# A change to a kernel

A Trainium2 kernel in raw Bass. Each change is traced through the code before it is run; then its result is given, and at the end why.

## The inputs

From the reference program:

~~~python
kernel_name = 'mk_decoder_preln_d1_seqx_r8_9c7a1d'
~~~

The reference program's inputs, by name, type and shape:

~~~text
x: float32 [4, 512, 128]
ctx_768: float32 [4, 32, 96]
L0_attn_W_q: float32 [128, 128]
L0_attn_W_dkv: float32 [128, 32]
L0_attn_W_uk: float32 [32, 128]
L0_attn_W_uv: float32 [32, 128]
L0_attn_W_o: float32 [128, 128]
L0_attn_ln_gamma: float32 [32]
L0_attn_ln_beta: float32 [32]
L0_xattn_Wq: float32 [128, 512]
L0_xattn_Wk: float32 [96, 512]
L0_xattn_Wv: float32 [96, 512]
L0_xattn_Wo: float32 [512, 128]
L0_xattn_bo: float32 [128]
L0_ffn_w_gate: float32 [352, 128]
L0_ffn_w_up: float32 [352, 128]
L0_ffn_w_down: float32 [128, 352]
~~~

## The kernel

This version passes the check below. Parts that the changes do not touch are left out, as marked.

~~~python
import concourse.bass as bass
from concourse import mybir
from contextlib import ExitStack
B, S, DM = 4, 512, 128
P = 128
NT = S // P
H, HD = 16, 8
LAT = 32
NG, GH = 4, 4
XH, XD, XK, CW = 8, 64, 32, 96
XI = XH * XD
FF = 352
BLK = 16
FFB = FF // BLK
WALL = 3 * P + 3 * P + FF
R = 4
RX = R + 1
G2 = 2
EPS = 1e-5
SCALE = float(HD) ** -0.5
XSCALE = float(XD) ** -0.5
ROUND = 1.5 * 2.0 ** 22
BIT_DOWN = 1.0 - 2.0 ** -24
GRID = 2.0 ** 22
SIXTH_UP = (1.0 + 2.0 ** -23) / 6.0
NEG = -1.0e30
SPLIT = 6 * HD
Q_PARTS = [0, 1, 2, 0, 1, 0]
K_PARTS = [0, 0, 0, 1, 1, 2]
MX_BANK, PV_BANK = 4, 7
ORDERS = [[(0, 0), (0, 1), (1, 0), (1, 1), (2, 0), (2, 1), (3, 0), (3, 1)],
# ... lines 32 to 34 left out
SUBS = [(b, i, half) for b in range(B) for i, half in ORDERS[b]]
NSUB = len(SUBS)
HH = H // 2
NSTACK = 3
PAIRS = [1, 2, 4, 4]
def before(counts):
    return [sum(counts[:n]) for n in range(len(counts) + 1)]
MAXES = before([2 * PAIRS[i] for _, i, _ in SUBS])
SCORES = before([i + 1 for _, i, _ in SUBS])
FIRST_OF = [min(u for u, (_, _, half) in enumerate(SUBS) if SUBS[u][0] == b and half == h) for b in range(B) for h in range(2)]
LAST_OF = [max(u for u, (_, _, half) in enumerate(SUBS) if SUBS[u][0] == b and half == h) for b in range(B) for h in range(2)]
ROWS = sorted((max(u for u, sub in enumerate(SUBS) if sub[:2] == (b, t)) + 1, t) for b in range(B) for t in range(NT))
ROW_READY, ROW_TILE = [u for u, _ in ROWS], [t for _, t in ROWS]
T = 100
LAST = (B - 1) * NT
SPACE = RX * 3 * P + R * (6 * P + 3 * XH * XK + 3 * FF + 3 * P)
HALF = 64
TWO_MINUS_ONES = -(1.0 + 0xBF80 * 2.0 ** -23)
SUB_AT = [0, 20, 40, 80, 120, 180, 240, 320, 400, 480, 540, 620, 680, 720, 740, 780, 800, 880, 940, 980, 1060, 1080, 1140, 1180, 1200, 1280, 1360, 1420, 1480, 1520, 1560, 1580]
PAIR_AT = {0: [-105], 1: [-105, -85], 2: [-105, -90, -75, -60], 3: [-105, -85, -65, -45]}
MAX_AT = {0: [-104, -103], 1: [-104, -103, -84, -83], 2: [-104, -103, -89, -88, -74, -73, -59, -58], 3: [-104, -103, -84, -83, -64, -63, -44, -43]}
PARTS_AT = {0: [-82, -80], 1: [-62, -60], 2: [-42, -40], 3: [-22, -20]}
TURN_AT = {0: [-78], 1: [-58], 2: [-38], 3: [-18]}
NROWS_AT = {0: [-77], 1: [-57], 2: [-37], 3: [-17]}
PLACE_AT = {0: [-76], 1: [-56], 2: [-36], 3: [-16]}
SCORE_AT = {0: [0], 1: [0, 20], 2: [0, 20, 40], 3: [0, 20, 40, 60]}
EXP_AT = {0: [1], 1: [1, 21], 2: [1, 21, 41], 3: [1, 21, 41, 61]}
VALUE_AT = {0: [30, 34, 40, 41, 42, 43], 1: [50, 54, 60, 61, 62, 63], 2: [70, 74, 80, 81, 82, 83], 3: [90, 94, 100, 101, 102, 103]}
PROJECT_AT = {"stats": 0, "mv": 1, "var": 2, "rstd": 3, "shift": 5, "xn": 20, "xnT_mm": 30, "xnT": 31, "lat_mm": 40, "lat": 41,
              "lat_stats": 80, "lat_mv": 81, "lat_var": 82, "lat_rstd": 83, "lat_shift": 85, "latn": 100, "latT_mm": 130, "latT": 131,
              "rope0": 63, "cos0": 63, "swap0": 63, "sin0": 70, "rope1": 152, "cos1": 152, "swap1": 152, "sin1": 170,
              "sum0": 101, "high0": 111, "rest0": 121, "mid0": 142, "low0": 152, "sum1": 180, "high1": 191,
              "rest1": 192, "mid1": 200, "low1": 201, "store0": 153, "store1": 202, "stacks0": 203, "stacks1": 350,
              "values": 470, "va": 471}
PROJECT_AT_0 = {"stats": -40, "mv": -38, "var": -36, "rstd": -34, "xn": -20, "xnT_mm": 0, "xnT": 1, "lat_mm": 10, "lat": 11,
                "rope0": 12, "cos0": 13, "swap0": 14, "sin0": 24, "lat_stats": 20, "lat_mv": 21, "lat_var": 22,
                "lat_rstd": 23, "latn": 23, "latT_mm": 30, "latT": 31, "rope1": 40, "cos1": 42, "swap1": 44,
                "sin1": 46, "sum0": 41, "high0": 42, "rest0": 45, "mid0": 47, "low0": 50, "sum1": 49, "high1": 50,
                "rest1": 52, "mid1": 53, "low1": 54, "store0": 55, "store1": 56, "stacks0": 57, "stacks1": 58,
                "values": 60, "va": 61, "selq0": 51, "outq0": 51, "selq1": 52, "outq1": 52, "selq2": 53, "outq2": 53, "selq3": 54, "outq3": 54, "selk0": 55, "outk0": 55, "selk1": 56, "outk1": 56, "selk2": 57, "outk2": 57, "selk3": 58, "outk3": 58}
ROW_AT = {"attT_mm": 20, "attT": 21, "o_mm": 40, "x1": 41, "stats2": 42, "mv2": 43, "var2": 50, "rstd2": 51, "xn2T_mm": 90, "xn2T": 91, "sim": 110, "xmax": 111, "xsh": 112, "xexp": 120, "xden": 130,
# ... lines 76 to 80 left out
ROW_AT_END = dict(ROW_AT)
ROW_FIRST = [66, 146, 266, 426, 646, 706, 806, 831, 1086, 1166, 1206, 1231, 1386, 1506, 1586, 1626]
SET_UP_AT = [-328, -318, -308, -298, -288, -278, -268, -258, -228, -218, -208]
WEIGHT_AT = {"va0": -415, "va1": -414, "sorted": -413, "clear": -400, "max": -340, "scale": -338, "recip": -336, "norm": -334,
             "exp": -300, "clamp": -298, "sum": -296, "round": -280, "dq": -278, "bias": -218, "centred": -216, "vwosum": -217, "later": -372, "ones": -413, "nosel": -442, "sel": -417}
START, END = -T * (NG + 1), T * (4 * B + 6)
def decoder_layer(nc, x, ctx_768, L0_attn_W_q, L0_attn_W_dkv, L0_attn_W_uk, L0_attn_W_uv, L0_attn_W_o,
# ... lines 88 to 90 left out
    ALU, ACT, AX = mybir.AluOpType, mybir.ActivationFunctionType, mybir.AxisListType
    parts_dram = nc.dram_tensor("parts_dram", (2, 6, H * HD, S), bf16).ap()
    ctx = ExitStack()
    with ctx:
        def sb(name, shape, dt=f32):
            return ctx.enter_context(nc.sbuf_tensor(name, shape, dt))
        def pb(name, cols=512, dt=f32):
            return ctx.enter_context(nc.psum_tensor(name, [P, cols], dt))
        space = sb("space", [P, SPACE])
        used = {"early": 0, "late": 0}
        def carve(user, shape):
            size = 1
            for d in shape[1:]:
                size *= d
            at = used[user]
            used[user] += size
            assert used[user] <= SPACE
            ap = space[0:shape[0], at:at + size]
            if len(shape) == 3:
                return ap.rearrange("p (a b) -> p a b", a=shape[1])
            if len(shape) == 4:
                return ap.rearrange("p (a b c) -> p a b c", a=shape[1], b=shape[2])
            return ap
        def early(shape):
            return carve("early", shape)
        def late(shape):
            return carve("late", shape)
        def sem(name):
            return ctx.enter_context(nc.semaphore(name))
        wq_in = sb("wq_in", [P, DM])
        wuk_in = sb("wuk_in", [P, DM])
        wq = sb("wq", [P, DM])
        wdkv = sb("wdkv", [P, LAT])
        wuk = sb("wuk", [P, DM])
        wuv = sb("wuv", [P, DM])
        wo = sb("wo", [P, DM])
        gamma = sb("gamma", [LAT, 1])
        beta = sb("beta", [LAT, 1])
        bo = sb("bo", [P, DM])
        cos = sb("cos", [P, S])
        sin = sb("sin", [P, S])
        sel = early([P, 3 * HH // 2 * P]).bitcast(bf16).rearrange("p (s a c m) -> p s a c m", s=2, a=3, c=HH // 2)
        minus = sb("minus", [P, 1])
        context = early([B * XK, CW])
        contextT = early([CW, B * XK])
        kx = early([P, 2, XI // P, B * XK])
        vx = early([P, 2, XI // P, B * XK])
        xwqT = early([P, XI // P, DM])
        xwq = early([P, XI])
        xwk = early([CW, XI])
        xwv = early([CW, XI])
        wraw = early([P, WALL])
        wnorm = early([P, WALL])
        wexp = early([P, WALL])
        xwo = early([P, XI // P, DM])
        wqk = sb("wqk", [P, B, XH, XK])
        vwo = sb("vwo", [P, 2, B, DM])
        vwoc = sb("vwoc", [P, 2, B, DM])
        vwosum = sb("vwosum", [P, 2 * B])
        wscale = sb("wscale", [P, WALL // BLK])
        wrecip = sb("wrecip", [P, WALL // BLK])
        wguT = sb("wguT", [P, 2, FF])
        wdT = sb("wdT", [P, 3, DM])
        ident = sb("ident", [P, P])
        identb = sb("identb", [P, P], bf16)
        centre = sb("centre", [P, P])
        causal = sb("causal", [P, S], bf16)
        later = sb("later", [P, HH // 2, P], bf16)
        summed = sb("summed", [P, 2, S], bf16)
        warm = sb("warm", [P, NT])
        halfneg = sb("halfneg", [P, NT])
        xin = sb("xin", [P, B, NT, DM])
        stats1 = sb("stats1", [P, NT, 6])
        mv1 = sb("mv1", [P, NT, 2])
        rstd1 = sb("rstd1", [P, NT])
        shift1 = sb("shift1", [P, NT])
        var1 = sb("var1", [P, NT])
        xn = sb("xn", [P, NT, DM])
        xnT = sb("xnT", [P, S])
        lat = sb("lat", [P, NT, LAT])
        statsl = sb("statsl", [P, NT, 6])
        mvl = sb("mvl", [P, NT, 2])
        rstdl = sb("rstdl", [P, NT])
        shiftl = sb("shiftl", [P, NT])
        varl = sb("varl", [P, NT])
        latn = sb("latn", [P, NT, LAT])
        latT = sb("latT", [P, S])
        turned = sb("turned", [P, 2, 2, S])
        roped, rest = turned[:, :, 0, :], turned[:, :, 1, :]
        parts = sb("parts", [P, 2, 3, S], bf16)
        qs = sb("qs", [P, NSTACK * HH // 2, S], bf16)
        ks = sb("ks", [P, NSTACK * HH // 2, S], bf16)
        va = sb("va", [P, NT, H, 32])
        rmax = sb("rmax", [P, G2, 2, HH // 2])
        nparts = sb("nparts", [P, G2, 2, 2, HH // 2], bf16)
        nrows = sb("nrows", [2 * HH, G2, P], bf16)
        probs = [sb(f"probs{i}", [P, NT, HH, P]) for i in range(G2)]
        oT = sb("oT", [P, G2, 2 * P])
        rsum = sb("rsum", [P, G2, HH])
        att = sb("att", [P, G2, NT, H, HD])
        attT = late([P, R, P])
        x1 = late([P, RX, DM])
# ... lines 193 to 225 left out
        stp = [st2[:, 0:512], st2[:, 512:1024]]
        mxp = [pb(f"mxp{i}") for i in range(3)]
        pvp = pb("pvp")
        misc = [pb(f"misc{i}") for i in range(2)]
        banks = misc + stp + mxp + [pvp]
        def bank_of(k, side):
            return side if k < B * NT - 2 else MX_BANK + k % 2
        names = """sel_ready first_mm firstq_d firstk_d later_ready vwosum_d centred_d truex_d bias_d shift1_d shiftl_d centre_ready va_ready consts_ready ones_ready cross_ready zeros_ready attn_w_loaded ffn_w_loaded xattn_w_loaded
            w_sorted w_max w_scale w_recip w_norm w_clamp w_exp w_sum w_round w_dq w_tr w_evac
            set_mm set_evac stats1_d mv1_d var1_d rstd1_d xn_d xnT_mm xnT_d lat_mm lat_d statsl_d mvl_d varl_d
            rstdl_d latn_d latT_mm latT_d rope_mm cos_d swapped_d turned_d roped_d high_d rest_d mid_d low_d v_mm va_d
            parts_stored0 parts_stored1 q_half0 q_half1 k_half0 k_half1
            mx_mm rmax_d nhigh_d nlow_d nrows_mm nrows_d nrows_placed0 nrows_placed1 st_mm probs_d pv_mm oT_d
            oTT_mm rsum_d att_d attT_mm attT_d o_mm x1_d stats2_d mv2_d var2_d rstd2_d xn2T_mm xn2T_d
            sim_mm xmax_d xsh_d xexp_d xden_d xrden_d xprob_d xprobT_mm xprobT_d xo_mm x2_d
# ... lines 241 to 246 left out
        def wait(eng, name, value):
            if not isinstance(value, int):
                eng.wait_ge(s[name], value)
                eng.nop(nofuse=True)
            elif value > 0:
                eng.wait_ge(s[name], value)
        def stack_of(b, half):
            return (2 * b + half) % NSTACK * HH // 2
        def key_tile(u, n):
            return SUBS[u][1] if n == 0 else n - 1
        def blocks(ap):
            return ap.rearrange("p (a c) -> p a c", c=BLK)
        def spread(ap, n):
            return ap.unsqueeze(2).to_broadcast([P, ap.shape[1], n])
        def rope_sum(eng, ops, b, side):
            n = 2 * b + side
            wait(eng, "turned_d", n + 1)
            ops.tensor_tensor(roped[:, side, :], turned[:, side, 0, :], turned[:, side, 1, :], ALU.add)\
                .then_inc(s["roped_d"], 1)
        def part_rest(eng, ops, b, side):
            n = 2 * b + side
            wait(eng, "high_d", n + 1)
            ops.tensor_tensor(rest[:, side, :], roped[:, side, :], parts[:, side, 0, :], ALU.subtract)\
                .then_inc(s["rest_d"], 1)
        def part_low(eng, ops, b, side):
            n = 2 * b + side
            wait(eng, "mid_d", n + 1)
            ops.tensor_tensor(parts[:, side, 2, :], rest[:, side, :], parts[:, side, 1, :], ALU.subtract)\
                .then_inc(s["low_d"], 1)
        block = ctx.enter_context(nc.Block())
        def by_tick(steps):
            due = {}
            for tick, step in steps:
                due.setdefault(tick, []).append(step)
            return due
# ... lines 282 to 291 left out
        def _(sp):
            def load_x(b):
                sp.dma_start(xin[:, b, :, :], x[b].rearrange("(t p) n -> p t n", p=P)).then_inc(x_loaded[b], 16)
# ... lines 295 to 308 left out
            def load_stacks(b, half):
# ... lines 310 to 312 left out
                if h < NSTACK:
                    wait(sp, "ones_ready", 2)
                for side, stack in ((0, qs), (1, ks)):
                    wait(sp, "parts_stored" + str(side), 48 * (b + 1))
                    src = parts_dram[side].rearrange("a (d h) n -> (a d) h n", h=H)
# ... lines 318 to 321 left out
            def place_max(u):
                wait(sp, "nrows_d", u + 1)
                b, i, half = SUBS[u]
                c = stack_of(b, half)
                for r in range(2):
                    sp.dma_start(qs[HALF * r + SPLIT:HALF * r + SPLIT + 2, c:c + HH // 2, i * P:(i + 1) * P],
                                 nrows[HH * r:HH * r + HH, u % G2, :]).then_inc(s["nrows_placed" + str(u % 2)], 16)
            def store(k):
                wait(sp, "outr_d", k + 1)
                b, t = k // NT, ROW_TILE[k]
                sp.dma_start(out0[b, t * P:(t + 1) * P, :], outr[:, k % NT, :]).then_inc(stored[k % NT], 16)
# ... lines 333 to 344 left out
                sp.dma_start(wraw[:, at:at + 2 * P].rearrange("p (c k) -> p c k", c=2),
                             src[0:2 * P].rearrange("(c p) k -> p c k", p=P)).then_inc(s["ffn_w_loaded"], 16)
                sp.dma_start(wraw[0:FF - 2 * P, at + 2 * P:at + 3 * P], src[2 * P:FF]).then_inc(s["ffn_w_loaded"], 16)
            sp.dma_start(wraw[:, 6 * P:WALL], L0_ffn_w_down).then_inc(s["ffn_w_loaded"], 16)
            for b in range(1, B):
                load_x(b)
            for tick in range(START, END):
                for n, _ in due_slots["place"].get(tick, ()):
                    place_max(n)
                for b, step in due_batches.get(tick, ()):
                    for side in range(2):
                        if step == f"store{side}":
                            store_parts(b, side)
                    for half in range(2):
                        if step == f"stacks{half}" and b + half > 0:
                            load_stacks(b, half)
                for k, step in due_rows.get(tick, ()):
                    if step == "out":
                        store(k)
            for t in range(NT):
                sp.wait_ge(stored[t], 16 * B)
        @block.gpsimd
        def _(pool):
            g = nc.gpsimd
            g.memset(wuk_in[:, :], 0.0)
            g.memset(wuv[:, :], 0.0)
            g.memset(wraw[:, :], 0.0).then_inc(s["zeros_ready"], 1)
            g.memset(halfneg[:, :], -0.5)
            g.memset(ident[:, :], 0.0)
            g.memset(identb[:, :], 0.0)
            g.memset(causal[:, :], 0.0).then_inc(s["consts_ready"], 1)
            pool.wait_ge(s["consts_ready"], 1)
            for m in (ident, identb):
                g.affine_select(out=m[:, :], in_=m[:, :], compare_op=ALU.not_equal, fill=1.0, base=0,
                                pattern=[[-1, P]], channel_multiplier=1)
            g.affine_select(out=causal[:, S - P:S], in_=causal[:, S - P:S], compare_op=ALU.is_ge, fill=NEG, base=0,
                            pattern=[[-1, P]], channel_multiplier=1)
            g.memset(latT[:, :], 0.0).then_inc(s["consts_ready"], 1)
            pool.wait_ge(s["consts_ready"], 2)
            g.tensor_scalar(centre[:, :], ident[:, :], 1.0 / DM, None, ALU.subtract).then_inc(s["centre_ready"], 1)
            def variance(mv, var, name, sl, n):
                wait(pool, "mv" + name, n + 1)
                g.tensor_scalar(var[:, sl], mv[:, sl, 1], EPS, None, ALU.add).then_inc(s["var" + name], 1)
            def deviation(var, rstd, name, sl, n):
                wait(pool, "var" + name, n + 1)
                g.tensor_tensor(rstd[:, sl], var[:, sl], halfneg[:, sl], ALU.pow).then_inc(s["rstd" + name], 1)
            def max_low(u):
                pool.wait_ge(s["nhigh_d"], u + 1)
                g.tensor_tensor(nparts[:, u % G2, :, 1, :], rmax[:, u % G2, :, :], nparts[:, u % G2, :, 0, :], ALU.subtract)\
                    .then_inc(s["nlow_d"], 1)
            def round_off(norm, expo, sum_name, round_name, n):
                wait(pool, sum_name, n + 1)
                g.tensor_tensor(norm, norm, expo, ALU.subtract).then_inc(s[round_name], 1)
            def scale_back(norm, scale, dst, round_name, dq_name, n):
                wait(pool, round_name, n + 1)
                g.tensor_tensor(blocks(dst), blocks(norm), spread(scale, BLK), ALU.mult).then_inc(s[dq_name], 1)
            def row(k, step):
                r = k % R
                if step == "var2":
                    variance(mv2, var2, "2_d", slice(r, r + 1), k)
                if step == "rstd2":
                    deviation(var2, rstd2, "2_d", slice(r, r + 1), k)
                if step == "xprob":
                    wait(pool, "xrden_d", k + 1)
                    wait(pool, "xprobT_mm", k - R + 1)
                    g.tensor_tensor(xprob[:, r, :].rearrange("p (h k) -> p h k", k=XK), xexp[:, r, :, :],
                                    spread(xrden[:, r, :], XK), ALU.mult).then_inc(s["xprob_d"], 1)
                if step == "var3":
                    wait(pool, "mv3_d", k + 1)
                    g.tensor_scalar(var3[:, r:r + 1], mv3[:, r:r + 1], 1.0 / DM, EPS, ALU.mult, ALU.add)\
                        .then_inc(s["var3_d"], 1)
                if step == "rstd3":
# ... lines 417 to 457 left out
            def weights(step):
                if step == "bias":
# ... lines 460 to 463 left out
                    products = vwo[:, :, :, :].rearrange("p c b n -> p (c b) n")
                    g.tensor_tensor(products, products, bo[:, :].unsqueeze(1).to_broadcast([P, 2 * B, DM]), ALU.add)\
                        .then_inc(s["bias_d"], 1)
                if step == "centred":
# ... lines 468 to 474 left out
                if step == "later":
                    g.memset(later[:, :, :], 0.0).then_inc(s["later_ready"], 1)
                    pool.wait_ge(s["later_ready"], 1)
                    g.affine_select(out=later[:, :, :], in_=later[:, :, :], compare_op=ALU.is_ge, fill=NEG, base=0,
                                    pattern=[[0, HH // 2], [1, P]], channel_multiplier=-1).then_inc(s["later_ready"], 1)
                if step == "clear":
                    g.memset(kx[:, :, :, :], 0.0)
# ... lines 482 to 501 left out
        def _(act):
            def copy(dst, src, scale=1.0):
                return nc.scalar.activation(dst, src, ACT.Copy, scale=scale)
            for dst, src in ((gamma[:, :], L0_attn_ln_gamma.rearrange("(p a) -> p a", a=1)),
# ... lines 506 to 508 left out
            def high_part(b, side):
                n = 2 * b + side
                wait(act, "roped_d", n + 1)
                wait(act, "parts_stored" + str(side), 48 * b)
                if b > 0:
                    act.wait_ge(s["first_mm"], HH // 2 * (side + 1))
                copy(parts[:, side, 0, :], roped[:, side, :]).then_inc(s["high_d"], 1)
            def mid_part(b, side):
                n = 2 * b + side
                wait(act, "rest_d", n + 1)
                copy(parts[:, side, 1, :], rest[:, side, :]).then_inc(s["mid_d"], 1)
            def norm_rows(src, dst, shift, rstd, done):
                for t in range(NT):
                    last = nc.scalar.activation(dst[:, t, :], src[:, t, :], ACT.Identity, bias=shift[:, t:t + 1],
                                                scale=rstd[:, t:t + 1])
                last.then_inc(s[done], 1)
            def project(b, step):
# ... lines 526 to 533 left out
                if step.startswith("outq"):
                    c = int(step[4])
                    act.wait_ge(s["first_mm"], c + 1)
                    copy(qs[:, c, :], banks[MX_BANK + 1 + c % 2][:, :]).then_inc(s["firstq_d"], 1)
                if step == "xnT":
                    act.wait_ge(s["xnT_mm"], b + 1)
# ... lines 540 to 545 left out
                if step == "latT":
                    act.wait_ge(s["latT_mm"], b + 1)
                    wait(act, "v_mm", b)
                    nc.scalar.activation(latT[0:LAT, :], misc[0][0:LAT, :], ACT.Identity, bias=beta[:, :],
                                         scale=gamma[:, :]).then_inc(s["latT_d"], 1)
                for side in range(2):
                    if step == f"swap{side}":
# ... lines 553 to 562 left out
            def values_in(b):
                act.wait_ge(s["v_mm"], b + 1)
                if b == 0:
                    act.wait_ge(s["va_ready"], 2)
                wait(act, "pv_mm", NT * 2 * b)
                copy(va[:, :, :, 0:HD], misc[0][:, :].rearrange("p (t h d) -> p t h d", t=NT, d=HD))\
                    .then_inc(s["va_d"], 1)
# ... lines 570 to 593 left out
            def exp_unit(u, n):
                act.wait_ge(s["st_mm"], SCORES[u] + n + 1)
                if n == 0:
                    wait(act, "pv_mm", u - 1)
                j = key_tile(u, n)
                nc.scalar.activation(probs[u % G2][:, j, :, :].rearrange("p h q -> p (h q)"), st2[:, :], ACT.Exp, scale=SCALE)\
                    .then_inc(s["probs_d"], 1)
            def max_high(u):
                act.wait_ge(s["rmax_d"], MAXES[u + 1])
                wait(act, "nrows_mm", u - 1)
                copy(nparts[:, u % G2, :, 0, :], rmax[:, u % G2, :, :]).then_inc(s["nhigh_d"], 1)
            def max_rows(u):
                act.wait_ge(s["nrows_mm"], u + 1)
                wait(act, "nrows_placed" + str(u % 2), 32 * (u // 2))
                copy(nrows[:, u % G2, :], banks[MX_BANK + 2][0:2 * HH, 0:P // 2].bitcast(bf16)).then_inc(s["nrows_d"], 1)
            def values_out(u):
                act.wait_ge(s["pv_mm"], u + 1)
                wait(act, "oTT_mm", u - 1)
                copy(oT[:, u % G2, :], pvp[:, 0:2 * P]).then_inc(s["oT_d"], 1)
            def row(k, step):
                r = k % R
# ... lines 615 to 654 left out
                if step == "expx":
                    act.wait_ge(s["normx_d"], k + 1)
                    wait(act, "roundx_d", k - R + 1)
                    nc.scalar.activation(expx[:, r, :], normx[:, r, :], ACT.Abs, scale=GRID).then_inc(s["expx_d"], 1)
                if step == "exph":
                    act.wait_ge(s["normh_d"], k + 1)
                    wait(act, "roundh_d", k - R + 1)
                    nc.scalar.activation(exph[:, r, :], tanh[:, r, :], ACT.Abs, scale=GRID).then_inc(s["exph_d"], 1)
                if step == "tanh":
                    act.wait_ge(s["gate_mm"], k + 1)
# ... lines 665 to 667 left out
                if step == "dqhT":
# ... lines 669 to 671 left out
                    copy(dqhT[0:FF - 2 * P, r, 2 * P:3 * P], banks[bank_of(k, 1)][0:FF - 2 * P, 2 * P:3 * P])\
                        .then_inc(s["dqhT_d"], 1)
            act.wait_ge(s["consts_ready"], 1)
            nc.scalar.activation(warm[:, :], halfneg[:, :], ACT.Exp)
            act.wait_ge(s["attn_w_loaded"], 16 * 9)
            act.wait_ge(s["consts_ready"], 2)
            for tick in range(START, END):
                for n, i in due_slots["exp"].get(tick, ()):
# ... lines 680 to 697 left out
        def _(dve):
            v = nc.vector
            def row_stats(src, stats, name, tiles, n, places=None):
                for t, at in zip(tiles, places or tiles):
                    last = v.bn_stats(stats[:, t, :], src[:, at, :])
                last.then_inc(s["stats" + name], 1)
            def row_moments(stats, mv, name, tiles, n):
                wait(dve, "stats" + name, n + 1)
                for t in tiles:
                    last = v.bn_aggr(mv[:, t, :], stats[:, t, :])
                last.then_inc(s["mv" + name], 1)
            def norm_rows(src, dst, mv, rstd, name, tiles, n, done, places=None):
                wait(dve, "rstd" + name, n + 1)
                for t, at in zip(tiles, places or tiles):
                    last = v.tensor_scalar(dst[:, t, :], src[:, at, :], mv[:, t, 0:1], rstd[:, t:t + 1],
                                           ALU.subtract, ALU.mult)
                last.then_inc(s[done], 1)
            def block_max(src, scale, max_name):
                v.tensor_reduce(scale, blocks(src), axis=AX.X, op=ALU.max, apply_absolute_value=True)\
                    .then_inc(s[max_name], 1)
            def block_scale(scale, max_name, scale_name, n):
                wait(dve, max_name, n + 1)
                v.tensor_scalar(scale, scale, SIXTH_UP, 1e-12, ALU.mult, ALU.max).then_inc(s[scale_name], 1)
            def block_recip(scale, recip, scale_name, recip_name, n):
                wait(dve, scale_name, n + 1)
                v.reciprocal(recip, scale).then_inc(s[recip_name], 1)
            def exponent(norm, expo, norm_name, exp_name, n):
                wait(dve, norm_name, n + 1)
                v.tensor_scalar(expo.bitcast(i32), norm.bitcast(i32), 0x7F800000, None, ALU.bitwise_and)\
                    .then_inc(s[exp_name], 1)
            def rounding(expo, exp_name, clamp_name, n):
                wait(dve, exp_name, n + 1)
                v.tensor_scalar(expo, expo, 1.0, ROUND, ALU.max, ALU.mult).then_inc(s[clamp_name], 1)
            def add_rounding(norm, expo, clamp_name, sum_name, n):
                wait(dve, clamp_name, n + 1)
                v.scalar_tensor_tensor(norm, norm, BIT_DOWN, expo, ALU.mult, ALU.add).then_inc(s[sum_name], 1)
            def to_grid(norm, size, size_name, done, n):
                wait(dve, size_name, n + 1)
                v.scalar_tensor_tensor(norm, size, ROUND, norm, ALU.max, ALU.subtract).then_inc(s[done], 1)
            def turn_cos(b, side):
                n = 2 * b + side
                dve.wait_ge(s["rope_mm"], n + 1)
                wait(dve, "low_d", n - 1)
                v.tensor_tensor(turned[:, side, 0, :], banks[MX_BANK][:, :], cos[:, :], ALU.mult)\
                    .then_inc(s["cos_d"], 1)
            def turn_sin(b, side):
                n = 2 * b + side
                dve.wait_ge(s["swapped_d"], n + 1)
                v.tensor_tensor(turned[:, side, 1, :], turned[:, side, 1, :], sin[:, :], ALU.mult)\
                    .then_inc(s["turned_d"], 1)
# ... lines 748 to 789 left out
            def sorted_weights():
                for dst, src in ((wq, wq_in), (wuk, wuk_in)):
                    last = v.tensor_copy(dst[:, :].rearrange("p (d h) -> p d h", d=HD),
                                         src[:, :].rearrange("p (h d) -> p d h", d=HD))
                last.then_inc(s["w_sorted"], 1)
            def weights(step):
                if step == "ones":
                    for at in (32, HALF + 32):
                        v.memset(ks[at:at + 32, HH // 2:NSTACK * HH // 2, :].rearrange("p c n -> p (c n)").bitcast(f32),
                                 TWO_MINUS_ONES).then_inc(s["ones_ready"], 1)
                if step == "nosel":
                    v.memset(sel[:, :, :, :, :].rearrange("p s a c m -> p (s a c m)").bitcast(f32), 0.0)\
                        .then_inc(s["sel_ready"], 1)
                if step == "sel":
                    dve.wait_ge(s["consts_ready"], 2)
                    dve.wait_ge(s["sel_ready"], 1)
                    v.tensor_reduce(minus[:, :], ident[:, :].rearrange("p (r c) -> p r c", r=2)[:, :, SPLIT:SPLIT + 2],
                                    axis=AX.XY, op=ALU.add)
                    for side in range(2):
                        for a in range(6):
                            for r in range(2):
                                at = HALF * r + HD * a
                                last = v.tensor_copy(sel[:, side, (Q_PARTS, K_PARTS)[side][a], :, at:at + HD],
                                                     identb[:, :].rearrange("p (d c r) -> p c r d", d=HD, r=2)[:, 0:HH // 2, r, :])
                    last.then_inc(s["sel_ready"], 1)
                if step == "vwosum":
                    dve.wait_ge(s["bias_d"], 2)
                    v.tensor_reduce(vwosum[:, :], vwo[:, :, :, :].rearrange("p c b n -> p (c b) n"), axis=AX.X, op=ALU.add)\
                        .then_inc(s["vwosum_d"], 1)
                if step == "va0":
                    v.memset(va[:, :, :, :], 0.0).then_inc(s["va_ready"], 1)
                if step == "va1":
                    dve.wait_ge(s["va_ready"], 1)
                    v.memset(va[:, :, :, HD:HD + 1], 1.0).then_inc(s["va_ready"], 1)
                if step == "sorted":
                    dve.wait_ge(s["attn_w_loaded"], 16 * 9)
                    sorted_weights()
                if step == "max":
                    dve.wait_ge(s["ffn_w_loaded"], 16 * 5)
                    block_max(wraw[:, :], wscale[:, :], "w_max")
                if step == "scale":
                    block_scale(wscale[:, :], "w_max", "w_scale", 0)
                if step == "recip":
                    block_recip(wscale[:, :], wrecip[:, :], "w_scale", "w_recip", 0)
                if step == "exp":
                    exponent(wnorm[:, :], wexp[:, :], "w_norm", "w_exp", 0)
                if step == "clamp":
                    rounding(wexp[:, :], "w_exp", "w_clamp", 0)
                if step == "sum":
                    add_rounding(wnorm[:, :], wexp[:, :], "w_clamp", "w_sum", 0)
            def max_unit(u, m):
                dve.wait_ge(s["mx_mm"], MAXES[u] + m + 1)
                if m == 0:
                    wait(dve, "nlow_d", u - 1)
                i = SUBS[u][1]
                w, k, n = P * (i + 1), HH // 2 // PAIRS[i], MAXES[u] + m
                wait(dve, "rmax_d", n - 1)
                for e in range(k):
                    c = m // 2 * k + e
                    last = v.tensor_tensor_reduce(out=summed[:, n % 2, e * w:(e + 1) * w],
                                                  in0=mxp[n % 3][:, e * w:(e + 1) * w], in1=causal[:, S - w:S],
                                                  scale=1.0, scalar=NEG, op0=ALU.add, op1=ALU.max,
                                                  accum_out=rmax[:, u % G2, m % 2, c:c + 1])
                last.then_inc(s["rmax_d"], 1)
            def sum_recip(u):
                dve.wait_ge(s["oTT_mm"], u + 1)
                o = pvp[:, 0:2 * P].rearrange("p (r h c) -> p r h c", r=2, c=32)
                v.reciprocal(rsum[:, u % G2, :].rearrange("p (r h) -> p r h", r=2), o[:, :, :, HD])\
                    .then_inc(s["rsum_d"], 1)
            def normalise(u):
                b, i, half = SUBS[u]
                dve.wait_ge(s["rsum_d"], u + 1)
                wait(dve, "attT_mm", NT * (b - 1))
                o = pvp[:, 0:2 * P].rearrange("p (r h c) -> p r h c", r=2, c=32)
                total = rsum[:, u % G2, :].rearrange("p (r h) -> p r h", r=2).unsqueeze(3)
                v.tensor_tensor(att[:, b % G2, i, HH * half:HH * half + HH, :].rearrange("p (h r) d -> p r h d", r=2),
                                o[:, :, :, 0:HD], total.to_broadcast([P, 2, HH // 2, HD]), ALU.mult)\
                    .then_inc(s["att_d"], 1)
            def row(k, step):
                r = k % R
                sim = banks[bank_of(k, 0)][:, 0:XH * XK].rearrange("p (h k) -> p h k", k=XK)
                if step == "stats2":
                    dve.wait_ge(s["x1_d"], k + 1)
                    row_stats(x1, stats2, "2_d", [r], k, [k % RX])
                if step == "mv2":
                    row_moments(stats2, mv2, "2_d", [r], k)
                if step == "xmax":
                    dve.wait_ge(s["sim_mm"], k + 1)
                    v.tensor_reduce(xmax[:, r, :], sim, axis=AX.X, op=ALU.max).then_inc(s["xmax_d"], 1)
                if step == "xsh":
                    dve.wait_ge(s["xmax_d"], k + 1)
                    wait(dve, "xexp_d", k - R + 1)
                    v.tensor_tensor(xsh[:, r, :, :], sim, spread(xmax[:, r, :], XK), ALU.subtract)\
                        .then_inc(s["xsh_d"], 1)
                if step == "xden":
                    dve.wait_ge(s["xexp_d"], k + 1)
                    v.tensor_reduce(xden[:, r, :], xexp[:, r, :, :], axis=AX.X, op=ALU.add).then_inc(s["xden_d"], 1)
                if step == "xrden":
                    dve.wait_ge(s["xden_d"], k + 1)
# ... lines 889 to 902 left out
                if step == "gated":
                    dve.wait_ge(s["tanh_d"], k + 1)
                    v.scalar_tensor_tensor(gated[:, r, :], tanh[:, r, :], 1.0, banks[bank_of(k, 1)][:, 0:FF], ALU.add,
                                           ALU.mult).then_inc(s["gated_d"], 1)
                if step == "hid":
# ... lines 908 to 938 left out
        def _(pe):
            mm, tr = nc.tensor.matmul, nc.tensor.transpose
            reader = [None, None] + 2 * [("probs_d", SCORES[NSUB])] + 4 * [None]
            def claim(bank, name, count):
                if reader[bank]:
                    wait(pe, *reader[bank])
                reader[bank] = (name, count)
                return banks[bank]
            def project(b, step):
# ... lines 948 to 968 left out
                for side in range(2):
                    if step == f"rope{side}":
# ... lines 971 to 973 left out
                        if side == 1:
                            pe.wait_ge(s["latT_d"], b + 1)
                        mm(m[:, :], (wq, wuk)[side][:, :], (xnT, latT)[side][:, :], start=True, stop=True)\
                            .then_inc(s["rope_mm"], 1)
                for side in range(2):
                    if step.startswith("sel" + "qk"[side]):
                        c = int(step[4])
                        if c == 0:
# ... lines 982 to 984 left out
                        for n in range(3):
                            last = mm(m[:, :], sel[:, side, n, c, :], parts[:, side, n, :], start=(n == 0), stop=(n == 2))
                        last.then_inc(s["first_mm"], 1)
                if step == "values":
                    values_in(b)
            def values_in(b):
                pe.wait_ge(s["latT_d"], b + 1)
                m = claim(0, "va_d", b + 1)
                for t in range(NT):
                    last = mm(m[:, t * P:(t + 1) * P], latT[:, t * P:(t + 1) * P], wuv[:, :], start=True, stop=True)
                last.then_inc(s["v_mm"], 1)
            def set_up(step):
# ... lines 997 to 1006 left out
                elif step in (1, 2):
                    for c in range(XI // P):
                        last = mm(m[:, c * P:(c + 1) * P], (xwk, xwv)[step - 1][:, c * P:(c + 1) * P],
                                  contextT[:, :], start=True, stop=True)
                elif step == 3:
                    for c in range(XI // P):
                        last = mm(m[:, c * P:(c + 1) * P], xwq[:, c * P:(c + 1) * P], centre[:, :], start=True, stop=True)
                elif step in (4, 5):
                    for i in range(4):
                        h = 4 * (step - 4) + i
                        last = mm(m[:, i * P:(i + 1) * P], xwqT[:, h // 2, :], kx[:, h % 2, h // 2, :],
                                  start=True, stop=True)
                elif step in (6, 7):
                    for b in range(B):
                        for i in range(4):
                            h = 4 * (step - 6) + i
                            last = mm(m[32 * i:32 * i + 32, b * P:(b + 1) * P],
                                      vx[:, h % 2, h // 2, b * XK:(b + 1) * XK], xwo[:, h // 2, :],
                                      start=True, stop=True, tile_position=(0, 32 * i))
                elif step in (8, 9):
                    for c in range(3):
                        w = min(P, FF - c * P)
                        at = (3 * (step - 8) + c) * P
                        last = tr(m[:, c * P:c * P + w], wraw[0:w, at:at + P], ident[0:w, 0:w])
                else:
                    for c in range(3):
                        w = min(P, FF - c * P)
                        last = tr(m[0:w, c * P:(c + 1) * P], wraw[:, 6 * P + c * P:6 * P + c * P + w], ident[:, :])
                last.then_inc(s["set_mm"], 1)
            def max_pair(u, p):
                b, i, half = SUBS[u]
                if p == 0 and u == FIRST_OF[2 * b + half]:
                    wait(pe, "k_half" + str(half), 32 * (b + half))
                    wait(pe, "q_half" + str(half), 32 * (b + half))
                    if b + half == 0:
                        pe.wait_ge(s["firstq_d"], HH // 2)
                        pe.wait_ge(s["firstk_d"], HH // 2)
                w, k = P * (i + 1), HH // 2 // PAIRS[i]
                units = [claim(MX_BANK + n % 3, "rmax_d", n + 1) for n in (MAXES[u] + 2 * p, MAXES[u] + 2 * p + 1)]
                for e in range(k):
                    c = stack_of(b, half) + p * k + e
                    for r in range(2):
                        rows = slice(HALF * r, HALF * r + SPLIT)
                        last = mm(units[r][:, e * w:(e + 1) * w], qs[rows, c, i * P:(i + 1) * P], ks[rows, c, 0:w],
                                  start=True, stop=True)
                        if e == k - 1:
                            last.then_inc(s["mx_mm"], 1)
            def max_rows(u):
                pe.wait_ge(s["nlow_d"], u + 1)
                m = claim(MX_BANK + 2, "nrows_d", u + 1)[0:2 * HH, 0:P // 2].bitcast(bf16)
                tr(m[:, :], nparts[:, u % G2, :, :, :].rearrange("p r a h -> p (r a h)"), identb[:, :])\
                    .then_inc(s["nrows_mm"], 1)
            def score_unit(u, n):
                if n == 0:
                    pe.wait_ge(s["nrows_placed" + str(u % 2)], 32 * (u // 2 + 1))
                wait(pe, "probs_d", SCORES[u] + n)
                b, i, half = SUBS[u]
                j = key_tile(u, n)
                if u == 0 and n == 0:
                    pe.wait_ge(s["later_ready"], 2)
                if n == 0:
                    for r in range(2):
                        mm(stp[r][:, :], identb[:, :], later[:, :, :].rearrange("p h q -> p (h q)"), start=True, stop=False)
                for h in range(HH // 2):
                    c = stack_of(b, half) + h
                    for r in range(2):
                        rows = slice(HALF * r, HALF * r + SPLIT + 2)
                        last = mm(stp[r][:, h * P:(h + 1) * P], ks[rows, c, j * P:(j + 1) * P],
                                  qs[rows, c, i * P:(i + 1) * P], start=(n > 0), stop=(n > 0 or h == HH // 2 - 1))
                last.then_inc(s["st_mm"], 1)
            def values(u, r):
                b, i, half = SUBS[u]
                if r == 0:
                    pe.wait_ge(s["probs_d"], SCORES[u + 1])
                    pe.wait_ge(s["va_d"], b + 1)
                    claim(PV_BANK, "oT_d", u + 1)
                for j in range(i + 1):
                    for h in range(HH // 2):
                        last = mm(pvp[32 * h:32 * h + 32, r * P:(r + 1) * P], va[:, j, HH * half + 2 * h + r, :],
                                  probs[u % G2][:, j, HH // 2 * r + h, :], start=(j == 0), stop=(j == i),
                                  tile_position=(0, 32 * h))
                if r == 1:
                    last.then_inc(s["pv_mm"], 1)
            def values_turned(u):
                pe.wait_ge(s["oT_d"], u + 1)
                m = claim(PV_BANK, "att_d", u + 1)
                for r in range(2):
                    last = tr(m[:, r * P:(r + 1) * P], oT[:, u % G2, r * P:(r + 1) * P], ident[:, :])
                last.then_inc(s["oTT_mm"], 1)
            def row(k, step):
                r, b, t = k % R, k // NT, ROW_TILE[k]
                if step == "attT_mm":
                    pe.wait_ge(s["att_d"], ROW_READY[k])
                    m = claim(bank_of(k, 0), "attT_d", k + 1)
                    tr(m[:, 0:P], att[:, b % G2, t, :, :].rearrange("p h d -> p (h d)"), ident[:, :])\
                        .then_inc(s["attT_mm"], 1)
                if step == "o_mm":
                    pe.wait_ge(s["attT_d"], k + 1)
                    m = claim(bank_of(k, 0), "x1_d", k + 1)
                    mm(m[:, 0:DM], ident[:, :], xin[:, b, t, :], start=True, stop=False)
                    mm(m[:, 0:DM], attT[:, r, :], wo[:, :], start=False, stop=True).then_inc(s["o_mm"], 1)
                if step == "xn2T_mm":
                    pe.wait_ge(s["x1_d"], k + 1)
                    m = claim(bank_of(k, 0), "xn2T_d", k + 1)
                    tr(m[:, 0:P], x1[:, k % RX, :], ident[:, :]).then_inc(s["xn2T_mm"], 1)
                if step == "sim":
                    pe.wait_ge(s["xn2T_d"], k + 1)
                    m = claim(bank_of(k, 0), "xsh_d", k + 1)
                    mm(m[:, 0:XH * XK], xn2T[:, r, :], wqk[:, b, :, :].rearrange("p h k -> p (h k)"),
                       start=True, stop=True).then_inc(s["sim_mm"], 1)
                if step == "xprobT_mm":
                    pe.wait_ge(s["xprob_d"], k + 1)
# ... lines 1119 to 1122 left out
                if step == "xo":
# ... lines 1124 to 1126 left out
                    m = claim(bank_of(k, 0), "x2_d", k + 1)
                    mm(m[:, 0:DM], xn2T[:, r, :], centre[:, :], start=True, stop=False)
                    for c in range(2):
                        last = mm(m[:, 0:DM], xprobT[:, k % RX, c * P:(c + 1) * P], vwoc[:, c, b, :],
                                  start=False, stop=(c == 1))
                    last.then_inc(s["xo_mm"], 1)
                if step == "dqxT_mm":
# ... lines 1134 to 1136 left out
                if step == "gate":
                    pe.wait_ge(s["dqxT_d"], k + 1)
                    m = claim(bank_of(k, 1), "gated_d", k + 1)
                    mm(m[:, 0:FF], dqxT[:, r, :], wguT[:, 0, :], start=True, stop=True).then_inc(s["gate_mm"], 1)
                if step == "up":
                    m = claim(bank_of(k, 1), "hid_d", k + 1)
                    mm(m[:, 0:FF], dqxT[:, r, :], wguT[:, 1, :], start=True, stop=True).then_inc(s["up_mm"], 1)
                if step == "dqhT_mm":
                    pe.wait_ge(s["dqh_d"], k + 1)
# ... lines 1146 to 1150 left out
                if step == "down":
# ... lines 1152 to 1160 left out
                    last.then_inc(s["down_mm"], 1)
            pe.wait_ge(s["consts_ready"], 2)
            for tick in range(START, END):
                for n, i in due_slots["score"].get(tick, ()):
# ... lines 1165 to 1180 left out
_INS = ['x', 'ctx_768', 'L0_attn_W_q', 'L0_attn_W_dkv', 'L0_attn_W_uk', 'L0_attn_W_uv', 'L0_attn_W_o',
        'L0_attn_ln_gamma', 'L0_attn_ln_beta', 'L0_xattn_Wq', 'L0_xattn_Wk', 'L0_xattn_Wv', 'L0_xattn_Wo',
        'L0_xattn_bo', 'L0_ffn_w_gate', 'L0_ffn_w_up', 'L0_ffn_w_down']
def rope_tables():
    import numpy as np
    half = HD // 2
    inv_freq = (np.float32(1.0) / np.power(np.float32(10000.0), np.arange(half, dtype=np.float32) / np.float32(half)))
    angles = np.arange(S, dtype=np.float32)[None, :] * inv_freq.astype(np.float32)[:, None]
    rows = np.arange(H * HD) // H % half
    sign = np.where(np.arange(H * HD) < H * half, -1, 1).astype(np.float32)[:, None]
    return np.cos(angles).astype(np.float32)[rows], sign * np.sin(angles).astype(np.float32)[rows]
def kernel(**inputs):
# ... lines 1193 to 1199 left out
    for name, a in [(n, inputs[n]) for n in _INS] + [("rope_cos", cos), ("rope_sin", sin)]:
        a = _np.ascontiguousarray(a)
        arrays[f"in_{name}"] = a
        args[name] = nc.dram_tensor(f"in_{name}", a.shape, _mybir.dt.from_np(a.dtype), kind="ExternalInput").ap()
    args["out0"] = nc.dram_tensor("out_0", (B, S, DM), _mybir.dt.float32, kind="ExternalOutput").ap()
# ... lines 1205 to 1208 left out
~~~

## The check

Each version is built for the chip and then run in the instruction-level simulator with its race detector on. The run must end, and the outputs must be finite and agree with the reference within bounds. A version can fail by a data race, a semaphore race, a deadlock, NaN or inf, wrong values, a read of memory that it has not written, or a refusal by the build. The simulator fills memory that was never written with NaN and refuses most reads of bytes that still belong to an earlier tile. The race detector takes semaphore waits and drains, with what follows from them, as order. Queue order serves between TensorE's matmuls and transposes, except in the row-tile case below; on another engine it does not order a compute instruction's write after an earlier compute instruction's read, whatever the distance. It also counts as data races, when nothing orders them, two engines on one PSUM bank and 32-partition quadrant, reads included; two matmuls from different row tiles of one tiling mode into one bank and quadrant; and two Pool instructions in which different Q7 cores both read or both write the same 16 partitions, the cores being counted from each operand's start partition. A wait on an engine's compute instruction covers its earlier compute instructions. Most reads of SBUF or PSUM bytes last written under another tensor's name are refused, padding included.

## Change 1, to the kernel above

~~~diff
--- before.py
+++ after.py
@@ -129,7 +129,7 @@
         bo = sb("bo", [P, DM])
         cos = sb("cos", [P, S])
         sin = sb("sin", [P, S])
-        sel = early([P, 3 * HH // 2 * P]).bitcast(bf16).rearrange("p (s a c m) -> p s a c m", s=2, a=3, c=HH // 2)
+        sel = early([P, 3 * HH // 2 * P]).bitcast(bf16).rearrange("p (u a c m) -> p u a c m", u=2, a=3, c=HH // 2)
         minus = sb("minus", [P, 1])
         context = early([B * XK, CW])
         contextT = early([CW, B * XK])
@@ -154,9 +154,8 @@
         ident = sb("ident", [P, P])
         identb = sb("identb", [P, P], bf16)
         centre = sb("centre", [P, P])
-        causal = sb("causal", [P, S], bf16)
+        causal = sb("causal", [P, HH // 2, P], bf16)
         later = sb("later", [P, HH // 2, P], bf16)
-        summed = sb("summed", [P, 2, S], bf16)
         warm = sb("warm", [P, NT])
         halfneg = sb("halfneg", [P, NT])
         xin = sb("xin", [P, B, NT, DM])
@@ -372,13 +371,13 @@
             g.memset(halfneg[:, :], -0.5)
             g.memset(ident[:, :], 0.0)
             g.memset(identb[:, :], 0.0)
-            g.memset(causal[:, :], 0.0).then_inc(s["consts_ready"], 1)
+            g.memset(causal[:, :, :], 0.0).then_inc(s["consts_ready"], 1)
             pool.wait_ge(s["consts_ready"], 1)
             for m in (ident, identb):
                 g.affine_select(out=m[:, :], in_=m[:, :], compare_op=ALU.not_equal, fill=1.0, base=0,
                                 pattern=[[-1, P]], channel_multiplier=1)
-            g.affine_select(out=causal[:, S - P:S], in_=causal[:, S - P:S], compare_op=ALU.is_ge, fill=NEG, base=0,
-                            pattern=[[-1, P]], channel_multiplier=1)
+            g.affine_select(out=causal[:, :, :], in_=causal[:, :, :], compare_op=ALU.is_ge, fill=NEG, base=0,
+                            pattern=[[0, HH // 2], [-1, P]], channel_multiplier=1)
             g.memset(latT[:, :], 0.0).then_inc(s["consts_ready"], 1)
             pool.wait_ge(s["consts_ready"], 2)
             g.tensor_scalar(centre[:, :], ident[:, :], 1.0 / DM, None, ALU.subtract).then_inc(s["centre_ready"], 1)
@@ -843,14 +842,10 @@
                     wait(dve, "nlow_d", u - 1)
                 i = SUBS[u][1]
                 w, k, n = P * (i + 1), HH // 2 // PAIRS[i], MAXES[u] + m
-                wait(dve, "rmax_d", n - 1)
-                for e in range(k):
-                    c = m // 2 * k + e
-                    last = v.tensor_tensor_reduce(out=summed[:, n % 2, e * w:(e + 1) * w],
-                                                  in0=mxp[n % 3][:, e * w:(e + 1) * w], in1=causal[:, S - w:S],
-                                                  scale=1.0, scalar=NEG, op0=ALU.add, op1=ALU.max,
-                                                  accum_out=rmax[:, u % G2, m % 2, c:c + 1])
-                last.then_inc(s["rmax_d"], 1)
+                c = m // 2 * k
+                v.tensor_reduce(rmax[:, u % G2, m % 2, c:c + k],
+                                mxp[n % 3][:, 0:k * w].rearrange("p (e w) -> p e w", w=w), axis=AX.X, op=ALU.max)\
+                    .then_inc(s["rmax_d"], 1)
             def sum_recip(u):
                 dve.wait_ge(s["oTT_mm"], u + 1)
                 o = pvp[:, 0:2 * P].rearrange("p (r h c) -> p r h c", r=2, c=32)
@@ -1047,10 +1042,11 @@
                     c = stack_of(b, half) + p * k + e
                     for r in range(2):
                         rows = slice(HALF * r, HALF * r + SPLIT)
-                        last = mm(units[r][:, e * w:(e + 1) * w], qs[rows, c, i * P:(i + 1) * P], ks[rows, c, 0:w],
-                                  start=True, stop=True)
-                        if e == k - 1:
-                            last.then_inc(s["mx_mm"], 1)
+                        mm(units[r][:, e * w:(e + 1) * w], qs[rows, c, i * P:(i + 1) * P], ks[rows, c, 0:w],
+                           start=(e == 0), stop=False)
+                for r in range(2):
+                    mm(units[r][:, 0:k * w].rearrange("p (e w) -> p e w", w=w)[:, :, w - P:w], identb[:, :],
+                       causal[:, 0:k, :], start=False, stop=True).then_inc(s["mx_mm"], 1)
             def max_rows(u):
                 pe.wait_ge(s["nlow_d"], u + 1)
                 m = claim(MX_BANK + 2, "nrows_d", u + 1)[0:2 * HH, 0:P // 2].bitcast(bf16)
~~~

### Trace

1. The diff, hunk by hunk.
 - `sel`: rearrange letter `s` becomes `u`; same carve of `space`.
 - `causal`: `[P, S]` becomes `[P, HH // 2, P]` bf16. `summed` is deleted.
 - Pool set-up: memset and `affine_select` over all of `causal`, with a two-dimensional pattern.
 - `max_unit` (VectorE): the `rmax_d` wait and the loop of `tensor_tensor_reduce` become one `tensor_reduce` from `mxp[n % 3]` to `rmax`.
 - `max_pair` (TensorE): flags change to `start=(e == 0), stop=False`; two mask matmuls are added per pair, and they carry the `mx_mm` increments. Banks 4 to 6.

2. `sel`. The carve is 3*8//2*128 = 1536 fp32, which is 3072 bf16 elements, and 2*3*4*128 = 3072. The axis order is unchanged, and later lines index by position or use their own letters (`nosel`). Nothing but a name changes.

3. `causal` size and contents. 4*128 = 512 bf16 per partition, as before, and `summed` releases 2 KiB, so space shrinks. The pattern `[[0, HH // 2], [-1, P]]` with `channel_multiplier=1` gives p - c for every block: `is_ge` keeps 0.0 where c <= p, and fills NEG where c > p. The output partition of the max matmul is the query (`qs[..., i * P:(i + 1) * P]` is stationary) and the free axis is the key, so c > p is a future key on the diagonal tile. This is the mask that the old last 128 columns held, now repeated four times. The two-dimensional form has the same kind of pattern as the `later` select, on the same engine, in SBUF.

4. Who orders those bytes before TensorE reads them? The memset increments `consts_ready` to 1, Pool waits for 1, and `affine_select` follows. The `latT` memset then increments to 2. TensorE runs `pe.wait_ge(s["consts_ready"], 2)` before its tick loop. The check says that a wait on an engine's compute instruction covers its earlier compute instructions, so both `identb` and `causal` are complete. The select reads and writes the same partitions in place, so each Q7 core stays on its own. This closes at the `consts_ready` 2 wait.

5. Shapes in `max_pair`. PAIRS = [1, 2, 4, 4] and HH // 2 = 4.
 - i=0: w=128, k=4, k*w=512; mask output `[128, 4, 128]` at columns 0:128 of each block.
 - i=1: w=256, k=2, k*w=512; mask at columns 128:256 and 384:512.
 - i=2: w=384, k=1; mask at 256:384.
 - i=3: w=512, k=1; mask at 384:512.
 The moving operand `causal[:, 0:k, :]` is `[128, k, 128]`, matching the output, at most 512 columns, in one bank. Partition dimension 0 is untouched and the later steps stay inside the bank. `identb` and `causal` are both bf16, and the output is fp32 PSUM. All legal for TensorE.

6. Does accumulation add and overwrite where intended? The Trainium skill's PSUM page says that a first matmul clears the bits over the whole 2 KiB bank in the quadrants written, and that later ones overwrite where the bit is clear. For i=0: e=0 starts, clears the bank and writes 0:128; e=1, 2, 3 with start False meet clear bits and overwrite 128:512; the mask meets set bits everywhere and adds. For i=1: e=0 clears and writes 0:256, e=1 overwrites 256:512, and the mask adds on two strips. For i=3 one matmul writes all 512 columns, and the mask adds to the last 128. M is 128, so all four quadrants take part alike. Had each e kept `start=True`, bits of earlier blocks would be clear and the mask would overwrite scores; `start=(e == 0)` closes that.

7. Could another group open in those banks between e=0 and the mask? The two units use n%3 and (n+1)%3, always different banks. Both claims precede the loop, and the instructions follow consecutively in the TensorE queue. `max_rows` and the other claimants of banks 4 to 6 can only come before or after the whole pair. Closed.

8. Row tiles. r=0 reads rows 0:48 and r=1 reads rows 64:112, two row tiles, but into different banks. The mask uses all 128 rows and goes to each bank after that bank's row-tiled matmuls. Is that a cross-row-tile conflict? The counted case is two matmuls "from different row tiles of one tiling mode"; the full array is another mode, so the mask and a row-tiled matmul are not such a pair, and queue order serves. Across uses, bank n%3 is met by n and n+3, of opposite r and thus different row tiles. `claim(MX_BANK + n % 3, "rmax_d", n + 1)` makes TensorE wait for the reduce of n, which itself waited on `mx_mm`. Since the mask now carries the increment, its completion covers the earlier matmuls.

9. Counts. Old: one `mx_mm` per r at e = k-1, so two per pair. New: one per mask, two per pair, r=0 first. For u=0, i=0: MAXES[0]=0, one pair, values 1 and 2; `max_unit(0, 0)` waits for 1 and `max_unit(0, 1)` for 2. For i=3: four pairs, eight increments, matching 2*PAIRS. At m=5 with i=3, the wait is MAXES[u]+6, the r=1 mask of pair 2. `rmax_d` still gets one increment per unit, so `max_high` at MAXES[u+1] and the claims keep their thresholds. The last unit obeys the same sums.

10. A suspicion: the VectorE read at `mx_mm` n+1 overlaps TensorE still writing the other unit. For m even, the r=1 mask may run while VectorE reads bank n%3, but it writes bank (n+1)%3. The r=0 mask increments its own unit only after all e matmuls of that unit have been issued earlier. No shared bank.

11. The reduce. Input `[128, k, w]` from PSUM, one tensor input, fp32; output `rmax[:, u % G2, m % 2, c:c + k]` is `[128, k]` in SBUF. With c = m//2*k: i=0 gives 0:4; i=1 gives 0:2 then 2:4; i=3 gives single columns 0 to 3. These are the old `c` values. All k*w columns were written in step 6, so no unwritten read occurs.

12. The removed wait `wait(dve, "rmax_d", n - 1)`. It guarded reuse of `summed[:, n % 2]`, which is gone. Does `rmax` still need it? Slices within u are disjoint. Reuse by u+2 waits at m == 0 on `nlow_d` u-1 in that unit's own numbering, meaning that Pool's subtraction for u-2 is done; that subtraction waited on `nhigh_d`, so ScalarE's read is done too, and ScalarE waited on all the `rmax_d` writes. Closed by `wait(dve, "nlow_d", u - 1)`.

13. Values. Identity times mask gives 0 or bf16 NEG, finite, plus products 0*NEG = -0. Unmasked scores gain zero, masked ones become about -1e30, and the diagonal is always kept, so the maximum equals the old one. There is no infinity and no NaN.

14. Stop flags. For i=1 to 3 some columns never meet a `stop=True` matmul before VectorE reads. The skill says that `last_mm` behaves the same as 0x0 and permits a synchronised read inside a group, so on a chip the `mx_mm` wait is what matters.

15. Uses of `causal` or `summed` in left-out lines cannot be examined; every printed use of `causal` is adapted, and no printed use of `summed` remains. No fault was found. The riskiest new access is the full-array mask accumulating onto row-tiled results in `units[r]`; `start=(e == 0)`, queue order across modes and the increment on the mask close it. The forecast is that the version passes.

Verdict before the run: it passes the check (chance of passing: 88 in 100).

### Result

The version passed the check.

## Why change 1 passed

A near version read memory that it had not written, or went out of bounds:

~~~text
RuntimeError: Attempt to read data for sbuf tensor latT (id: 50) accessed memory that's partially uninitialized
~~~

From that version to this one:

~~~diff
--- before.py
+++ after.py
@@ -378,5 +378,6 @@
                                 pattern=[[-1, P]], channel_multiplier=1)
             g.affine_select(out=causal[:, :, :], in_=causal[:, :, :], compare_op=ALU.is_ge, fill=NEG, base=0,
-                            pattern=[[0, HH // 2], [-1, P]], channel_multiplier=1).then_inc(s["consts_ready"], 1)
+                            pattern=[[0, HH // 2], [-1, P]], channel_multiplier=1)
+            g.memset(latT[:, :], 0.0).then_inc(s["consts_ready"], 1)
             pool.wait_ge(s["consts_ready"], 2)
             g.tensor_scalar(centre[:, :], ident[:, :], 1.0 / DM, None, ALU.subtract).then_inc(s["centre_ready"], 1)
@@ -1043,5 +1044,5 @@
                         rows = slice(HALF * r, HALF * r + SPLIT)
                         mm(units[r][:, e * w:(e + 1) * w], qs[rows, c, i * P:(i + 1) * P], ks[rows, c, 0:w],
-                           start=True, stop=False)
+                           start=(e == 0), stop=False)
                 for r in range(2):
                     mm(units[r][:, 0:k * w].rearrange("p (e w) -> p e w", w=w)[:, :, w - P:w], identb[:, :],
~~~

The version most easily breaks at the Pool set-up, where `causal` is reshaped beside the line `g.memset(latT[:, :], 0.0).then_inc(s["consts_ready"], 1)`. That memset does two jobs. It raises `consts_ready` to 2, which TensorE awaits before reading `causal` and `identb`, and it writes all 128 partitions of `latT`.

The only other printed writer, the `latT` activation, fills `latT[0:LAT, :]`, 32 partitions. Yet `rope1` streams `(xnT, latT)[side][:, :]` and `values_in` loads `latT[:, t * P:(t + 1) * P]`, both over 128 partitions. `wuk_in` and `wuv` are zeroed first, and zero weights hide finite rows but not unwritten ones.

In the near version the increment sat on `affine_select` and the memset was gone, so the count still reached 2 while partitions 32 to 127 stayed unwritten. Its message names `latT` as partially uninitialized. The rule, from the check, is that a version can fail by a read of memory that it has not written.

The max change holds through `start=(e == 0)`: the PSUM skill page says `first_mm` clears bits over the whole bank, so with i=0 only the first of four blocks may clear them, or the mask would overwrite the earlier blocks' scores. The near version's `start=True` there was not reached as a reported fault; its values are not run.

On a chip. No chip run of this version is shown, and a pass in the simulator leaves that open.

The trace in hindsight. The forecast was right. Step 6 decided the accumulation: one `start` per bank, later blocks overwriting on clear bits, the mask adding. Steps 4, 8 and 9 closed the ordering and counts. Step 4 used the `latT` memset only as a carrier of `consts_ready`; that it also initialises partitions 32 to 127 of `latT` went unsaid. The pass settles, for the checker, step 8's doubt about the full-array mask after row-tiled matmuls and step 14's about stop flags. Step 15 left uses in omitted lines open; the pass shows none that fails.

To carry over. When matmuls sharing a PSUM bank become one accumulation group, check that only the first clears the bits. When set-up code beside a semaphore count is edited, check that every write carrying an increment survives, for its data as well as its count.
